# Rebalancing the middle and output-projection phases across the engines, with finer waits on the low halves of z

A Trainium2 kernel in raw Bass, reviewed for correctness before it was run.

## The reference

~~~python
import numpy as np
import jax
import jax.numpy as jnp
def _softmax(x, axis=-1):
    return jax.nn.softmax(x, axis=axis)
def _gelu(x):
    return jax.nn.gelu(x, approximate=True)
def _silu(x):
    return jax.nn.silu(x)
def _sigmoid(x):
    return jax.nn.sigmoid(x)
def _layernorm(x, axis=-1, eps=1e-05):
    m = jnp.mean(x, axis=axis, keepdims=True)
    v = jnp.var(x, axis=axis, keepdims=True)
    return (x - m) / jnp.sqrt(v + eps)
def _scatter_add(tgt, idx, src, axis=0):
    return tgt.at[idx].add(src)
def _segment_sum(src, seg, n):
    return jax.ops.segment_sum(src, seg, n)
kernel_name = 'mk_prb_d1_jaxref_r2_31404b'
def setup_inputs(seed: int=0):
    np.random.seed(seed)
    _w = jnp.asarray
    def _L0_attn_setup():
        import jax, jax.numpy as jnp
        import numpy as np
        D_MODEL = 1024
        NHEAD = 16
        LN_EPS = 1e-05
        key = jax.random.key(seed)
        ks = jax.random.split(key, 6)
        scale = 1.0 / np.sqrt(D_MODEL)
        return {'x': jax.random.normal(ks[0], (4, 2048, D_MODEL), dtype=jnp.float32), 'Wq': jax.random.normal(ks[1], (D_MODEL, D_MODEL), dtype=jnp.float32) * scale, 'Wv': jax.random.normal(ks[2], (D_MODEL, D_MODEL), dtype=jnp.float32) * scale, 'Wg': jax.random.normal(ks[3], (D_MODEL, D_MODEL), dtype=jnp.float32) * scale, 'Wo': jax.random.normal(ks[4], (D_MODEL, D_MODEL), dtype=jnp.float32) * scale, 'beta': jnp.full((NHEAD,), -0.2, dtype=jnp.float32), 'ln_g': jnp.ones((D_MODEL,), dtype=jnp.float32), 'ln_b': jnp.zeros((D_MODEL,), dtype=jnp.float32)}
    _L0_attn_in = _L0_attn_setup()
    def _L0_ffn_setup():
        import jax, jax.numpy as jnp
        import numpy as np
        B, S, D = (1, 512, 1024)
        E, K, F = (64, 8, 384)
        C = 128
        def _moe(x, router_w, w1, v1, w2):
            T = x.shape[0]
            logits = x @ router_w.T
            probs = jax.nn.softmax(logits, axis=-1)
            wts, idx = jax.lax.top_k(probs, K)
            wts = wts / jnp.sum(wts, axis=-1, keepdims=True)
            R = T * K
            e_flat = idx.reshape(-1)
            tok = jnp.arange(R) // K
            order = jnp.argsort(e_flat)
            e_s, tok_s = (e_flat[order], tok[order])
            w_s = wts.reshape(-1)[order]
            counts = jnp.bincount(e_flat, length=E)
            starts = jnp.cumsum(counts) - counts
            pos = jnp.arange(R) - starts[e_s]
            valid = pos < C
            pos_c = jnp.minimum(pos, C - 1)
            xg = jnp.zeros((E, C, D), x.dtype).at[e_s, pos_c].add(jnp.where(valid[:, None], x[tok_s], 0.0))
            h = jax.nn.silu(jnp.einsum('ecd,efd->ecf', xg, w1)) * jnp.einsum('ecd,efd->ecf', xg, v1)
            y = jnp.einsum('ecf,efd->ecd', h, w2)
            yr = y[e_s, pos_c] * jnp.where(valid, w_s, 0.0)[:, None]
            return jnp.zeros((T, D), x.dtype).at[tok_s].add(yr)
        key = jax.random.key(seed)
        k0, k1, k2, k3, k4 = jax.random.split(key, 5)
        return {'hidden_states': jax.random.normal(k0, (B, S, D), jnp.float32), 'router_w': jax.random.normal(k1, (E, D), jnp.float32) * 0.02, 'w1': jax.random.normal(k2, (E, F, D), jnp.float32) * 0.02, 'v1': jax.random.normal(k3, (E, F, D), jnp.float32) * 0.02, 'w2': jax.random.normal(k4, (E, F, D), jnp.float32) * 0.02}
    _L0_ffn_in = _L0_ffn_setup()
    _d = {'L0_attn_x': _L0_attn_in['x'], 'L0_attn_Wq': _L0_attn_in['Wq'], 'L0_attn_Wv': _L0_attn_in['Wv'], 'L0_attn_Wg': _L0_attn_in['Wg'], 'L0_attn_Wo': _L0_attn_in['Wo'], 'L0_attn_beta': _L0_attn_in['beta'], 'L0_attn_ln_g': _L0_attn_in['ln_g'], 'L0_attn_ln_b': _L0_attn_in['ln_b'], 'L0_ffn_router_w': _L0_ffn_in['router_w'], 'L0_ffn_w1': _L0_ffn_in['w1'], 'L0_ffn_v1': _L0_ffn_in['v1'], 'L0_ffn_w2': _L0_ffn_in['w2']}
    _x0 = _d['L0_attn_x']
    _d['L0_attn_x'] = jax.random.normal(jax.random.fold_in(jax.random.key(seed), 1), (4, 1024, 1024), dtype=_x0.dtype)
    del _x0
    return _d
def reference(L0_attn_x, L0_attn_Wq, L0_attn_Wv, L0_attn_Wg, L0_attn_Wo, L0_attn_beta, L0_attn_ln_g, L0_attn_ln_b, L0_ffn_router_w, L0_ffn_w1, L0_ffn_v1, L0_ffn_w2):
    def _L0_attn_ref(x, Wq, Wv, Wg, Wo, beta, ln_g, ln_b):
        import jax, jax.numpy as jnp
        import numpy as np
        D_MODEL = 1024
        NHEAD = 16
        LN_EPS = 1e-05
        B, S, D = x.shape
        H = NHEAD
        Dh = D // H
        q = (x @ Wq).reshape(B, S, H, Dh)
        v = (x @ Wv).reshape(B, S, H, Dh)
        lam = jax.nn.sigmoid(beta)[None, :, None]
        v_t = jnp.moveaxis(v, 1, 0)
        def step(prev, vt):
            new = lam * prev + vt
            return (new, new)
        _, rest = jax.lax.scan(step, v_t[0], v_t[1:])
        states = jnp.concatenate([v_t[:1], rest], axis=0)
        states = jnp.moveaxis(states, 0, 1)
        y = (q * states).reshape(B, S, D)
        mu = jnp.mean(y, axis=-1, keepdims=True)
        var = jnp.var(y, axis=-1, keepdims=True)
        y = (y - mu) * jax.lax.rsqrt(var + LN_EPS) * ln_g + ln_b
        gate = jax.nn.silu(x @ Wg)
        y = y * gate
        return y @ Wo
    def _L0_ffn_ref(hidden_states, router_w, w1, v1, w2):
        import jax, jax.numpy as jnp
        import numpy as np
        B, S, D = (1, 512, 1024)
        E, K, F = (64, 8, 384)
        C = 128
        def _moe(x, router_w, w1, v1, w2):
            T = x.shape[0]
            logits = x @ router_w.T
            probs = jax.nn.softmax(logits, axis=-1)
            wts, idx = jax.lax.top_k(probs, K)
            wts = wts / jnp.sum(wts, axis=-1, keepdims=True)
            R = T * K
            e_flat = idx.reshape(-1)
            tok = jnp.arange(R) // K
            order = jnp.argsort(e_flat)
            e_s, tok_s = (e_flat[order], tok[order])
            w_s = wts.reshape(-1)[order]
            counts = jnp.bincount(e_flat, length=E)
            starts = jnp.cumsum(counts) - counts
            pos = jnp.arange(R) - starts[e_s]
            valid = pos < C
            pos_c = jnp.minimum(pos, C - 1)
            xg = jnp.zeros((E, C, D), x.dtype).at[e_s, pos_c].add(jnp.where(valid[:, None], x[tok_s], 0.0))
            h = jax.nn.silu(jnp.einsum('ecd,efd->ecf', xg, w1)) * jnp.einsum('ecd,efd->ecf', xg, v1)
            y = jnp.einsum('ecf,efd->ecd', h, w2)
            yr = y[e_s, pos_c] * jnp.where(valid, w_s, 0.0)[:, None]
            return jnp.zeros((T, D), x.dtype).at[tok_s].add(yr)
        b, s, d = hidden_states.shape
        x = hidden_states.transpose(1, 0, 2).reshape(s * b, d)
        out = _moe(x, router_w, w1, v1, w2)
        return out.reshape(s, b, d).transpose(1, 0, 2)
    x = L0_attn_x
    xn = _layernorm(x, axis=-1)
    x = x + _L0_attn_ref(xn, L0_attn_Wq, L0_attn_Wv, L0_attn_Wg, L0_attn_Wo, L0_attn_beta, L0_attn_ln_g, L0_attn_ln_b) + _L0_ffn_ref(xn, L0_ffn_router_w, L0_ffn_w1, L0_ffn_v1, L0_ffn_w2)
    return x
_drawn_inputs = setup_inputs
def setup_inputs(seed=0):
    import zlib
    import numpy as np
    out = dict(_drawn_inputs(seed))
    spreads = {'L0_attn_beta': (-0.20000000298023224, 0.6),
     'L0_attn_ln_g': (1.0, 0.2),
     'L0_attn_ln_b': (0.0, 0.1)}
    factors = {'L0_ffn_router_w': 3.898, 'L0_ffn_w1': 3.554, 'L0_ffn_v1': 3.427, 'L0_ffn_w2': 3.444}
    for name, (base, spread) in spreads.items():
        noise = np.random.default_rng([zlib.crc32(name.encode()), seed]).standard_normal(out[name].shape)
        drawn = base * np.exp(spread * noise) if base else spread * noise
        out[name] = jnp.asarray(drawn.astype(out[name].dtype))
    for name, factor in factors.items():
        out[name] = (out[name] * factor).astype(out[name].dtype)
    return out
~~~

## The kernel before

This version passed the check below.

Parts that the change does not touch are left out, as marked.

~~~python
from contextlib import ExitStack
import numpy as np
import concourse.bass as bass
from concourse import mybir
F32 = mybir.dt.float32
F32R = mybir.dt.float32r
I32 = mybir.dt.int32
ALU = mybir.AluOpType
ACT = mybir.ActivationFunctionType
AX_X = mybir.AxisListType.X
P = 128
TB = 512
NT = TB // P
SLOTS = 128
TOPK = 8
SEL = 64
EPB = 9
PIECES = 6
NEG = -3.0e38
EPS = 1e-5
def build(nc, x, proj_w, ew, router, lam_in, g_in, b_in, out, batches, seq, experts):
    D = x.shape[1]
    KC = D // P
    FF = ew.shape[3] * 4 // (KC * 2)
    FC = FF // P
    NTOK = batches * seq
    NB = NTOK // TB
    assert seq == 2 * TB and KC == 8 and experts == (NB - 1) * EPB + 1 and experts <= SEL
    PW = ew.shape[3]
    PK = KC // 4
    assert PW == PK * 2 * FF == FC * (D // 2)
    XW = D + SEL
    HT = 2 * TB * batches
    NPJ = 4 * KC
    RN = 1.0 / D
    ctx = ExitStack()
    with ctx:
        sem_of = {}
        def sem(name):
            sem_of[name] = ctx.enter_context(nc.semaphore(name))
# ... lines 41 to 43 left out
        slab = ctx.enter_context(nc.sbuf_tensor("slab", [P, slab_bytes // 4], F32))
# ... lines 45 to 134 left out
        psX = ctx.enter_context(nc.psum_tensor("psX", [P, 2, TB], F32))
        psH = ctx.enter_context(nc.psum_tensor("psH", [P, 2, TB], F32))
        psY = ctx.enter_context(nc.psum_tensor("psY", [P, 2, TB], F32))
        psA = ctx.enter_context(nc.psum_tensor("psA", [P, 2, TB], F32))
        chunks = lambda ps: ps[:, :, :].rearrange("p a (b c) -> p (a b) c", c=P)
        scratch = nc.dram_tensor("xn_scratch", (NTOK, XW), F32).ap()
# ... lines 141 to 173 left out
        s_pw = [sem(f"s_pw{u}") for u in range(2)]
        s_pwhi, s_pwlo = sem("s_pwhi"), sem("s_pwlo")
        s_pj = sem("s_pj")
        s_vq = sem("s_vq")
        s_go = sem("s_go")
        s_car = sem("s_car")
        s_st0 = sem("s_st0")
        s_sq = sem("s_sq")
        s_sum0 = sem("s_sum0")
        s_sum = sem("s_sum")
        s_smm = sem("s_smm")
        s_col = sem("s_col")
        s_rsy = sem("s_rsy")
        s_tT = sem("s_tT")
        s_t6 = sem("s_t6")
        s_ln = sem("s_ln")
        s_lnT = sem("s_lnT")
        s_l6 = sem("s_l6")
        s_sh = sem("s_sh")
        s_z = sem("s_z")
        s_zhi, s_zlo = sem("s_zhi"), sem("s_zlo")
        s_acc = sem("s_acc")
        s_otf = sem("s_otf")
        s_xnl = sem("s_xnl")
        s_xT = sem("s_xT")
        s_xhi, s_xlo = sem("s_xhi"), sem("s_xlo")
        s_ew = [sem(f"s_ew{u}") for u in range(3)]
        s_ewhi, s_ewlo = sem("s_ewhi"), sem("s_ewlo")
        s_ewu = sem("s_ewu")
        s_gi = sem("s_gi")
        s_g = sem("s_g")
        s_w = sem("s_w")
        s_gT = sem("s_gT")
        s_ghi, s_glo = sem("s_ghi"), sem("s_glo")
        s_si = sem("s_si")
        s_hh = sem("s_hh")
        s_hT = sem("s_hT")
        s_hhi, s_hlo = sem("s_hhi"), sem("s_hlo")
        s_ys = sem("s_ys")
        s_sci = sem("s_sci")
        s_sc = sem("s_sc")
        s_ysf = sem("s_ysf")
        s_passed = sem("s_passed")
        N_PAR = 4
        TKS = 7
        CS = 7
# ... lines 220 to 232 left out
        def each_qvg(eng, body):
            with eng.Fori(0, KC // 2) as mm:
                body(mm)
        def each_out(eng, last, body):
            if last:
                with eng.Fori(0, KC // 2 - 2) as mm:
# ... lines 239 to 251 left out
        def _(sp):
# ... lines 253 to 258 left out
            def load_x(row, u):
                sp.dma_start(xt[:, u, :], x[bass.ds(row, P), :]).then_inc(s_xld[u], 16)
            for u in range(8):
                load_x(row_of(0, u // NT, u % NT), u)
            def copy_x(b):
                sp.dma_start(out[bass.ds(b * TB, TB), :], x[bass.ds(b * TB, TB), :]).then_inc(s_x0, 16)
            def router_pair(pp, more):
                def store(h):
# ... lines 267 to 299 left out
            def load_piece(e, c, n_prev=None):
                if n_prev is not None:
                    sp.wait_ge(s_ewlo, n_prev)
                sp.dma_start(ew_raw[:, c % 3, :], ew[e, c, :, :]).then_inc(s_ew[c % 3], 16)
            def load_rest(e):
                for c in range(3):
# ... lines 306 to 315 left out
            load_proj(1, 3, 2)
            def run(j, e0, last):
                with_e = e0 is not None
                def qvg(mm):
# ... lines 320 to 334 left out
                def outp(mm, loads, splits):
                    if not last:
                        sp.wait_ge(s_xT, 4 * j + mm + 1)
                        sp.dma_start(xn[:, :], scratch[bass.ds((j + 1) * TB + mm * P, P), 0:D]
                                     ).then_inc(s_xnl, 16)
# ... lines 340 to 357 left out
        def _(pool):
# ... lines 359 to 375 left out
            def gather(e):
                pool.tensor_copy(g_idx[:, :], idx[:, bass.ds(e, 1)]).then_inc(s_gi, 1)
                wait_alone(pool, s_gi, e + 1)
                pool.indirect_dma_start(xg[:, :], None, scratch,
                                        bass.IndirectOffsetOnAxis(ap=g_idx[:, 0:1], axis=0)
                                        ).then_inc(s_g, 16)
            def gather_next(e):
                pool.wait_ge(s_gT, e + 1)
                pool.wait_ge(s_w, e + 1)
                gather(e + 1)
            def scatter(e):
                pool.tensor_copy(s_idx[:, :], idx[:, bass.ds(e, 1)]).then_inc(s_sci, 1)
                pool.wait_ge(s_sci, e + 1)
                wait_alone(pool, s_ys, e + 1)
                pool.indirect_dma_start(out, bass.IndirectOffsetOnAxis(ap=s_idx[:, 0:1], axis=0),
                                        ys[:, :], None, compute_op=ALU.add).then_inc(s_sc, 16)
                pool.wait_ge(s_sc, 16 * (e + 1))
                pool.sem_inc(s_ysf, 1)
            def add_sums(j, mm, h):
                i = KC * j + 2 * mm + h
                pool.wait_ge(s_sq, i + 1)
                pool.wait_ge(s_sum, i + 1)
                pool.tensor_tensor(y_sum[:, :], y_sum[:, :], yb[:, 2 * mm + h, :], ALU.add)
                pool.tensor_tensor(q_sum[:, :], q_sum[:, :], sq[:, :], ALU.add).then_inc(s_sum, 1)
            def run(j, e0, last):
                with_e = e0 is not None
                if with_e:
                    wait_alone(pool, s_smm, j)
                pool.memset(y_sum[:, :], 0.0)
                pool.memset(q_sum[:, :], 0.0).then_inc(s_sum0, 1)
                wait_alone(pool, s_sum0, j + 1)
                def qvg(mm):
                    if with_e:
                        gather_next(e0 + mm)
                    add_sums(j, mm, 0)
                    if with_e:
                        scatter(e0 + mm)
                    add_sums(j, mm, 1)
                each_qvg(pool, qvg)
                if with_e:
                    gather_next(e0 + 4)
                pool.wait_ge(s_col, CS * j + 4)
                pool.tensor_tensor(col[:, 4, :], col[:, 3, :], half[:, 0:NT], ALU.pow).then_inc(s_rsy, 1)
                for m in range(KC):
                    if with_e and m == KC // 2:
                        scatter(e0 + 4)
                    pool.wait_ge(s_zhi, KC * j + m + 1)
                    pool.tensor_tensor(z_lo[:, m, :], yb[:, m, :], z_hi[:, m, :].bitcast(F32),
                                       ALU.subtract).then_inc(s_zlo, 1)
                if not with_e:
                    pool.wait_ge(s_x0, 16 * NB)
                def outp(mm, loads, splits):
                    if with_e:
                        gather_next(e0 + 5 + mm)
                        scatter(e0 + 5 + mm)
                    pool.wait_ge(s_go, 16 * j + 8 + 2 * mm + 2 + 2)
                    pool.dma_start(out[bass.ds(j * TB, TB), bass.ds(mm * 2 * P, 2 * P)]
                                   .rearrange("(t p) c -> p t c", p=P), ot[:, :, :],
                                   accum_op=ALU.add).then_inc(s_acc, 16)
                    pool.wait_ge(s_acc, 16 * (4 * j + mm + 1))
                    pool.sem_inc(s_otf, 1)
                each_out(pool, last, outp)
                if not with_e:
                    pool.wait_ge(s_ix, 5)
                    pool.wait_ge(s_wst, 16 * NB * NT)
                    for u in range(8):
                        pool.wait_ge(s_xst[u], 16 * (NB // 2))
                    gather(0)
            phases(pool, run)
            scatter(experts - 1)
        @block.scalar
        def _(act):
# ... lines 448 to 450 left out
            act.wait_ge(s_vconst, 1)
            act.activation(r_hi[:, :, 0:SEL], r_raw[:, :, :], ACT.Copy).then_inc(s_rhi, 1)
            act.wait_ge(s_lnT, 1)
            act.activation(ln6T[:, :, :], chunks(psX), ACT.Copy).then_inc(s_l6, 1)
            def normalize(pp, h):
                act.wait_ge(s_nm, 2 * pp + h + 1)
# ... lines 457 to 460 left out
            def router_block(pp, h, more=True):
                q = 2 * pp + h
                dst = (z_hi, xT_hi)[h]
                for s in range(NT):
                    act.wait_ge(s_pT, NT * q + s + 1)
                    act.activation(dst[:, :, s * P:(s + 1) * P], chunks((psX, psH)[s % 2]),
                                   ACT.Copy).then_inc(s_phi, 1)
                if more:
                    normalize(pp + h, 1 - h)
                act.wait_ge(s_rt, q + 1)
                act.activation(lgT[:, :], psA[0:SEL, 0, :], ACT.Copy).then_inc(s_lgT, 1)
                act.wait_ge(s_shf, q + 1)
                act.activation(ex[:, :, :], shf[:, :, :], ACT.Exp).then_inc(s_ex, 1)
# ... lines 474 to 479 left out
            def proj_hi(n, slot, hf, used):
                act.wait_ge(s_pw[slot], 16 * (hf + 1))
                if used is not None:
                    act.wait_ge(s_pj, used)
                act.activation(pw_hi[:, slot, :, :], pw_raw[:, slot, :, :], ACT.Copy).then_inc(s_pwhi, 1)
            def piece_hi(e, c, used=True):
                act.wait_ge(s_ew[c % 3], 16 * (2 * e + c // 3 + 1))
                if used:
                    act.wait_ge(s_ewu, PIECES * e + c - 2)
                act.activation(ew_hi[:, c % 3, :], ew_raw[:, c % 3, :], ACT.Copy).then_inc(s_ewhi, 1)
            def silu_h(e):
                act.wait_ge(s_ewu, PIECES * e + 4)
                act.activation(sh[:, :], psH[:, 0, 0:FF], ACT.Silu).then_inc(s_si, 1)
            def hT_hi_of(e):
                act.wait_ge(s_hT, e + 1)
                act.activation(hT_hi[:, :, :].rearrange("p f c -> p (f c)"), psX[:, 0, 0:FF],
                               ACT.Copy).then_inc(s_hhi, 1)
            def y_out(e, part=None):
                if part != 1:
                    act.wait_ge(s_w, e + 1)
                    act.wait_ge(s_ysf, e + 1)
                for h in range(2) if part is None else (part,):
                    wait_alone(act, s_ewu, PIECES * e + 5 + h)
                    o = act.activation(ys[:, h * TB:(h + 1) * TB], psY[:, h, :], ACT.Copy,
                                       scale=w_tab[:, bass.ds(e, 1)])
                if part != 0:
                    o.then_inc(s_ys, 1)
            def gT_hi_of(e):
                wait_alone(act, s_g, 16 * (e + 1))
                act.activation(w_tab[:, bass.ds(e, 1)], xg[:, bass.ds(e + D, 1)], ACT.Copy).then_inc(s_w, 1)
                act.wait_ge(s_gT, e + 1)
                act.activation(gT_hi[:, :, :], chunks(psX), ACT.Copy).then_inc(s_ghi, 1)
            def hidden_part(e, c0=3):
                for c in range(c0, PIECES):
                    piece_hi(e, c)
                silu_h(e)
            def square(j, mm, h):
                act.wait_ge(s_vq, 16 * j + 4 * mm + 2 * h + 3)
                act.wait_ge(s_sum, KC * j + 2 * mm + h + 1)
                act.activation(sq[:, :], yb[:, 2 * mm + h, :], ACT.Square).then_inc(s_sq, 1)
            def gate(j, mm, h):
                act.wait_ge(s_pj, n1(j, mm, 3 * h + 2) + 1)
                act.activation(gb[:, 2 * mm + h, :], psA[:, h, :], ACT.Silu).then_inc(s_go, 1)
            def rows6(j):
                act.wait_ge(s_tT, j + 1)
                act.activation(tok6T[:, :], psA[:, 1, :], ACT.Copy).then_inc(s_t6, 1)
            def z_his(j, i):
                for m in (2 * i, 2 * i + 1):
                    act.wait_ge(s_z, 2 * KC * j + 4 * i + 3 + m % 2)
                    act.activation(z_hi[:, m, :], yb[:, m, :], ACT.Copy).then_inc(s_zhi, 1)
            def out_copy(j, mm, w):
                act.wait_ge(s_pj, n2(j, mm, w) + 1)
# ... lines 532 to 539 left out
            def run(j, e0, last):
                with_e = e0 is not None
                def qvg(mm):
                    e = None if not with_e else e0 + mm
                    S = lambda a: proj_hi(None, a % 2, half1(j, mm, a), n1(j, mm, a) - 1)
                    S(2)
                    S(3)
                    if with_e:
                        hT_hi_of(e)
                        piece_hi(e + 1, 0)
                    square(j, mm, 0)
                    gate(j, mm, 0)
                    S(4)
                    if with_e:
                        y_out(e)
                        piece_hi(e + 1, 1)
                        piece_hi(e + 1, 2)
                        gT_hi_of(e + 1)
                    S(5)
                    S(6)
                    square(j, mm, 1)
                    gate(j, mm, 1)
                    S(7)
                    if with_e:
                        hidden_part(e + 1)
                each_qvg(act, qvg)
                if with_e:
                    e = e0 + 4
                    hT_hi_of(e)
                    piece_hi(e + 1, 0)
                    y_out(e, 0)
                rows6(j)
                if with_e:
                    y_out(e, 1)
                    gT_hi_of(e + 1)
                    piece_hi(e + 1, 1)
                z_his(j, 0)
                if with_e:
                    piece_hi(e + 1, 2)
                z_his(j, 1)
                if with_e:
                    piece_hi(e + 1, 3)
                z_his(j, 2)
                z_his(j, 3)
                if with_e:
                    hidden_part(e + 1, c0=4)
                def outp(mm, loads, splits):
                    e = None if not with_e else e0 + 5 + mm
                    if with_e:
                        hT_hi_of(e)
                        piece_hi(e + 1, 0)
                    out_copy(j, mm, 0)
                    if with_e:
                        y_out(e)
                        gT_hi_of(e + 1)
                    if not last:
                        act.wait_ge(s_xT, 4 * j + mm + 2)
                        act.activation(xT_hi[:, :, bass.ds(mm * P, P)], chunks(psH), ACT.Copy).then_inc(s_xhi, 1)
                    if with_e:
                        piece_hi(e + 1, 1)
                        piece_hi(e + 1, 2)
                    if splits:
                        proj_hi(None, 0, half2(j, mm + 1), n2(j, mm, 1) + 1)
                        proj_hi(None, 1, half2(j, mm + 1), n2(j, mm, 1) + 1)
                    out_copy(j, mm, 1)
                    if with_e:
                        hidden_part(e + 1)
                each_out(act, last, outp)
                if not with_e:
                    for c in range(3):
                        piece_hi(0, c, used=False)
                    gT_hi_of(0)
                    hidden_part(0)
            phases(act, run)
            hT_hi_of(experts - 1)
            y_out(experts - 1)
        @block.vector
        def _(dve):
            dve.sem_inc(s_vq, 1)
            dve.memset(r_hi[:, :, :].bitcast(F32), 0.0)
            dve.memset(r_lo[:, :, :].bitcast(F32), 0.0)
            dve.memset(carry[:, :], 0.0).then_inc(s_car, 1)
            dve.memset(idx[:, :], 0)
            dve.memset(ones[:, :], 1.0)
            dve.memset(half[:, :], -0.5)
            dve.memset(wt[:, :, :, :], 0.0)
            for b in range(NB):
                dve.memset(keep[:, b:b + 1], float(b % 2))
# ... lines 628 to 639 left out
            for r in (0, 2):
                dve.tensor_copy(six[:, :, :, r], hi)
            dve.tensor_tensor(six[:, :, :, 1], ln2[:, :, :], hi, ALU.subtract).then_inc(s_ln, 1)
            dve.wait_ge(s_rhi, 1)
            dve.tensor_tensor(r_lo[:, :, 0:SEL], r_raw[:, :, :], r_hi[:, :, 0:SEL].bitcast(F32),
                              ALU.subtract).then_inc(s_rlo, 1)
            def norm_block(pp, h):
                q = 2 * pp + h
# ... lines 648 to 661 left out
            def lows(pp, h):
                dst, hi = ((z_lo, z_hi), (xT_lo, xT_hi))[h]
                for s in range(NT):
                    dve.wait_ge(s_phi, NT * (2 * pp + h) + s + 1)
                    c = slice(s * P, (s + 1) * P)
                    dve.tensor_tensor(dst[:, :, c], chunks((psX, psH)[s % 2]), hi[:, :, c].bitcast(F32),
                                      ALU.subtract).then_inc(s_plo, 1)
            def top8_of(pp, h):
                q = 2 * pp + h
                E = experts
# ... lines 672 to 680 left out
                dve.tensor_tensor(shf[:, :, :], lg[:, :, :], m8[:, :, 0:1].to_broadcast([P, NT, SEL]),
                                  ALU.subtract).then_inc(s_shf, 1)
                for s in range(NT):
                    o = dve.match_replace(rep[:, s, 0:E], m8[:, s, :], lg[:, s, 0:E], NEG)
# ... lines 685 to 720 left out
            def extract(src, into, n, steps, copied):
                dve.max(top8[0:src.shape[0], :], src).then_inc(steps, 1)
                dve.wait_ge(steps, 2 * n + 1)
                dve.tensor_copy(into[:, bass.ds(n * 8, 8)], top8[0:src.shape[0], :]).then_inc(copied, 1)
                dve.match_replace(src, top8[0:src.shape[0], :], src, -1.0).then_inc(steps, 1)
                wait_alone(dve, steps, 2 * n + 2)
            def proj_lo(n, slot):
                dve.wait_ge(s_pwhi, n + 1)
                dve.tensor_tensor(pw_lo[:, slot, :, :], pw_raw[:, slot, :, :], pw_hi[:, slot, :, :].bitcast(F32),
                                  ALU.subtract).then_inc(s_pwlo, 1)
            def piece_lo(e, c):
                dve.wait_ge(s_ewhi, PIECES * e + c + 1)
                dve.tensor_tensor(ew_lo[:, c % 3, :], ew_raw[:, c % 3, :], ew_hi[:, c % 3, :].bitcast(F32),
                                  ALU.subtract).then_inc(s_ewlo, 1)
            def hidden(e):
                dve.wait_ge(s_si, e + 1)
                dve.tensor_tensor(hh[:, :], psH[:, 1, 0:FF], sh[:, :], ALU.mult).then_inc(s_hh, 1)
            def hidden_part(e, c0=3):
                for c in range(c0, PIECES):
                    piece_lo(e, c)
                hidden(e)
            def hT_lo_of(e):
                dve.wait_ge(s_hhi, e + 1)
                dve.tensor_tensor(hT_lo[:, :, :].rearrange("p f c -> p (f c)"), psX[:, 0, 0:FF],
                                  hT_hi[:, :, :].rearrange("p f c -> p (f c)").bitcast(F32),
                                  ALU.subtract).then_inc(s_hlo, 1)
            def gT_lo_of(e):
                dve.wait_ge(s_ghi, e + 1)
                dve.tensor_tensor(gT_lo[:, :, :], chunks(psX), gT_hi[:, :, :].bitcast(F32),
                                  ALU.subtract).then_inc(s_glo, 1)
            def scan(j, mm, h):
                m = 2 * mm + h
                dve.wait_ge(s_pj, n1(j, mm, 3 * h) + 1)
                dve.tensor_tensor_scan(st[:, :], lam[:, bass.ds(m, 1)].to_broadcast([P, TB]), psA[:, h, :],
                                       start[:, bass.ds(m, 1)], ALU.mult, ALU.add).then_inc(s_vq, 1)
            def times_q(j, mm, h):
                m = 2 * mm + h
                dve.wait_ge(s_pj, n1(j, mm, 3 * h + 1) + 1)
                dve.wait_ge(s_vq, 16 * j + 4 * mm + 2 * h + 2)
                dve.tensor_tensor(yb[:, m, :], psA[:, 1 - h, :], st[:, :], ALU.mult).then_inc(s_vq, 1)
                dve.tensor_copy(carry[:, bass.ds(m, 1)], st[:, TB - 1:TB]).then_inc(s_car, 1)
            def z_of(j, i):
                pair = (2 * i, 2 * i + 1)
# ... lines 764 to 767 left out
                for m in pair:
                    dve.wait_ge(s_z, 2 * KC * j + 4 * i + 1 + m % 2)
                    dve.tensor_tensor(yb[:, m, :], yb[:, m, :], gb[:, m, :], ALU.mult).then_inc(s_z, 1)
            def token_var(j):
                own = lambda i: dve.wait_ge(s_col, CS * j + i)
# ... lines 773 to 777 left out
                own(2)
                dve.tensor_tensor(col[:, 2, :], col[:, 1, :], col[:, 2, :], ALU.subtract).then_inc(s_col, 1)
                own(3)
                dve.tensor_scalar(col[:, 3, :], col[:, 2, :], 0.0, EPS, ALU.max, ALU.add).then_inc(s_col, 1)
            def token_six(j):
# ... lines 783 to 790 left out
                for r in range(2):
                    dve.tensor_copy(six[:, :, :, r], hi)
                dve.tensor_tensor(six[:, :, :, 2], col[:, 0:2, :], hi, ALU.subtract).then_inc(s_col, 1)
            for n in range(2):
                proj_lo(n, n)
            def run(j, e0, last):
# ... lines 797 to 804 left out
                def qvg(mm):
                    e = None if not with_e else e0 + mm
                    S = lambda a: proj_lo(n1(j, mm, a), a % 2)
                    def round_(r):
                        if not with_e:
                            extract(keys[:, :], l1, 4 * mm + r, s_ext, s_l1)
                    round_(0)
# ... lines 812 to 816 left out
                    if with_e:
                        hT_lo_of(e)
                        piece_lo(e + 1, 0)
                    round_(2)
                    S(4)
                    if with_e:
                        piece_lo(e + 1, 1)
                        piece_lo(e + 1, 2)
                        gT_lo_of(e + 1)
                    round_(3)
                    scan(j, mm, 1)
                    S(5)
                    times_q(j, mm, 1)
                    S(6)
                    S(7)
                    if with_e:
                        hidden_part(e + 1)
                each_qvg(dve, qvg)
                token_var(j)
                if with_e:
                    e = e0 + 4
                    hT_lo_of(e)
                    piece_lo(e + 1, 0)
                else:
                    dve.wait_ge(s_l1, SLOTS // 8)
                    dve.tensor_copy(l2[:, 0:SLOTS], l1[0:SEL, :]).then_inc(s_lf, 1)
                token_six(j)
                z_of(j, 0)
                if with_e:
                    gT_lo_of(e + 1)
                    piece_lo(e + 1, 1)
                z_of(j, 1)
                if with_e:
                    piece_lo(e + 1, 2)
                z_of(j, 2)
                if with_e:
                    piece_lo(e + 1, 3)
                z_of(j, 3)
                if with_e:
                    hidden_part(e + 1, c0=4)
                if not with_e:
                    dve.wait_ge(s_l2, 16)
                    dve.wait_ge(s_lf, 1)
                def outp(mm, loads, splits):
                    if with_e:
                        e = e0 + 5 + mm
                        hT_lo_of(e)
                        piece_lo(e + 1, 0)
                        gT_lo_of(e + 1)
                    else:
                        for r in range(4):
                            extract(l2[:, :], lf, 4 * mm + r, s_mrg, s_lf)
                    if not last:
                        dve.wait_ge(s_xhi, 4 * j + mm + 1)
                        c = bass.ds(mm * P, P)
                        dve.tensor_tensor(xT_lo[:, :, c], chunks(psH), xT_hi[:, :, c].bitcast(F32),
                                          ALU.subtract).then_inc(s_xlo, 1)
                    if with_e:
                        piece_lo(e + 1, 1)
                        piece_lo(e + 1, 2)
                    if splits:
                        proj_lo(n2(j, mm, 2), 0)
                        proj_lo(n2(j, mm, 3), 1)
                    if with_e:
                        hidden_part(e + 1)
                each_out(dve, last, outp)
                if not with_e:
                    own = lambda i: dve.wait_ge(s_ix, i)
                    dve.wait_ge(s_lfT, 1)
                    dve.tensor_scalar(ka[:, :], psX[:, 0, 0:SEL], -1.0, float(2 * HT), ALU.mult,
                                      ALU.add).then_inc(s_ix, 1)
                    own(1)
                    dve.tensor_scalar(kb[:, :], ka[:, :], batches - 1, seq.bit_length() - 1, ALU.bitwise_and,
                                      ALU.logical_shift_left).then_inc(s_ix, 1)
                    own(2)
                    dve.tensor_scalar(kc[:, :], ka[:, :], HT - 1, batches.bit_length() - 1, ALU.bitwise_and,
                                      ALU.logical_shift_right).then_inc(s_ix, 1)
                    own(3)
                    dve.tensor_tensor(idx[:, 0:experts], kb[:, 0:experts], kc[:, 0:experts],
                                      ALU.add).then_inc(s_ix, 2)
                    for c in range(3):
                        piece_lo(0, c)
                    gT_lo_of(0)
                    hidden_part(0)
            phases(dve, run)
            hT_lo_of(experts - 1)
        @block.tensor
        def _(pe):
            def three(dst, l_hi, l_lo, r_hi_, r_lo_, first, last):
                pe.matmul(dst, l_hi, r_hi_, start=first, stop=False)
                pe.matmul(dst, l_hi, r_lo_, start=False, stop=False)
                return pe.matmul(dst, l_lo, r_hi_, start=False, stop=last)
            pe.wait_ge(s_const, 5)
            pe.wait_ge(s_vconst, 1)
# ... lines 911 to 943 left out
                    o = pe.transpose(psY[:, 0, s * P:(s + 1) * P], mk[:, s, :], ident[:, :])
                o.then_inc(s_mT, 1)
            def proj(n, bank, slot, hi, lo):
                pe.wait_ge(s_pwlo, n + 1)
                for k in range(KC):
                    o = three(psA[:, bank, :], pw_hi[:, slot, k, :], pw_lo[:, slot, k, :], hi[:, k, :],
                              lo[:, k, :], k == 0, k == KC - 1)
                o.then_inc(s_pj, 1)
            def qvg_proj(j, mm, a):
                vq = {0: 0, 2: 1, 3: 2, 5: 3}
                go = {0: -1, 1: 0, 4: 1}
                if a in vq:
                    pe.wait_ge(s_vq, 16 * j + 4 * mm + vq[a] + 1)
                if a in go:
                    pe.wait_ge(s_go, 16 * j + 2 * mm + go[a] + 2)
                proj(n1(j, mm, a), a % 2, a % 2, xT_hi, xT_lo)
            def out_proj(j, mm, w, tiles=(0, 1)):
                if 0 not in tiles:
                    pass
                elif w == 0:
                    pe.wait_ge(s_go, 16 * j + 7 + 2 * mm + 2)
                    pe.wait_ge(s_zlo, KC * (j + 1))
                    pe.wait_ge(s_pwlo, n2(j, mm, 1) + 1)
                else:
                    pe.wait_ge(s_go, 16 * j + 8 + 2 * mm + 2)
                for t in tiles:
                    c = slice((2 * w + t) * P, (2 * w + t + 1) * P)
                    for k in range(KC):
                        o = three(psA[:, w, t * 2 * P:(t + 1) * 2 * P], z_hi[:, k, c], z_lo[:, k, c],
                                  pw_hi[:, :, k, :], pw_lo[:, :, k, :], k == 0, k == KC - 1)
                if 1 in tiles:
                    o.then_inc(s_pj, 1)
            def gather_turn(e):
                pe.wait_ge(s_g, 16 * (e + 1))
                for k in range(KC):
                    o = pe.transpose(psX[:, k // 4, (k % 4) * P:(k % 4 + 1) * P], xg[:, k * P:(k + 1) * P],
                                     ident[:, :])
                o.then_inc(s_gT, 1)
            def hidden_mm(e, parts=range(4)):
                for c in parts:
                    if c == 0:
                        pe.wait_ge(s_glo, e + 1)
                    pe.wait_ge(s_ewlo, PIECES * e + c + 1)
                    for kk in range(PK):
                        k = PK * c + kk
                        for w in range(2):
                            cols = slice((2 * kk + w) * FF, (2 * kk + w + 1) * FF)
                            o = three(psH[:, w, 0:FF], gT_hi[:, k, :], gT_lo[:, k, :], ew_hi[:, c % 3, cols],
                                      ew_lo[:, c % 3, cols], k == 0, k == KC - 1)
                    o.then_inc(s_ewu, 1)
            def hidden_turn(e):
# ... lines 995 to 997 left out
                o.then_inc(s_hT, 1)
            def output_mm(e, halves=range(2)):
                for h in halves:
                    if h == 0:
                        pe.wait_ge(s_hlo, e + 1)
                    c = 4 + h
                    pe.wait_ge(s_ewlo, PIECES * e + c + 1)
                    for f in range(FC):
                        cols = slice(f * TB, (f + 1) * TB)
# ... lines 1007 to 1031 left out
            def run(j, e0, last):
                with_e = e0 is not None
                if with_e:
                    wait_alone(pe, s_xlo, 4 * j)
                def qvg(mm):
                    e = None if not with_e else e0 + mm
                    qvg_proj(j, mm, 0)
                    qvg_proj(j, mm, 1)
                    if with_e:
                        hidden_turn(e)
                    qvg_proj(j, mm, 2)
                    if with_e:
                        output_mm(e)
                        gather_turn(e + 1)
                    qvg_proj(j, mm, 3)
                    qvg_proj(j, mm, 4)
                    qvg_proj(j, mm, 5)
                    if with_e:
                        hidden_mm(e + 1)
                each_qvg(pe, qvg)
                e = None if not with_e else e0 + 4
                token_sums(j)
                if with_e:
                    hidden_turn(e)
                    output_mm(e, (0,))
                token_turn(j)
                if with_e:
                    output_mm(e, (1,))
                shifts(j, 0)
                if with_e:
                    gather_turn(e + 1)
                    hidden_mm(e + 1, (0,))
                for i in range(1, 4):
                    shifts(j, i)
                    if with_e:
                        hidden_mm(e + 1, (i,))
                def outp(mm, loads, splits):
                    out_proj(j, mm, 0)
                    if with_e:
                        e = e0 + 5 + mm
                        hidden_turn(e)
                        out_proj(j, mm, 1, (0,))
                        output_mm(e)
                        gather_turn(e + 1)
                    if not last:
                        pe.wait_ge(s_xnl, 16 * (4 * j + mm + 1))
                        for k in range(KC):
                            o = pe.transpose(psH[:, k // 4, (k % 4) * P:(k % 4 + 1) * P],
                                             xn[:, k * P:(k + 1) * P], ident[:, :])
                        o.then_inc(s_xT, 1)
                    out_proj(j, mm, 1, (1,) if with_e else (0, 1))
                    if with_e:
                        if not last:
                            pe.wait_ge(s_xlo, 4 * j + mm + 1)
                        hidden_mm(e + 1)
                each_out(pe, last, outp)
                if not with_e:
                    pe.wait_ge(s_lf, 1 + SLOTS // 8)
                    pe.transpose(psX[:, 0, 0:SEL], lf[:, :], ident[0:SEL, 0:SEL]).then_inc(s_lfT, 1)
                    pe.wait_ge(s_ix, 5)
                    gather_turn(0)
                    hidden_mm(0)
            phases(pe, run)
            hidden_turn(experts - 1)
            output_mm(experts - 1)
def kernel(L0_attn_x, L0_attn_Wq, L0_attn_Wv, L0_attn_Wg, L0_attn_Wo, L0_attn_beta, L0_attn_ln_g,
           L0_attn_ln_b, L0_ffn_router_w, L0_ffn_w1, L0_ffn_v1, L0_ffn_w2):
    import concourse.bacc as bacc
    from concourse.bass_utils import run_bass_kernel_spmd
    B, S, D = L0_attn_x.shape
    E, F, _ = L0_ffn_w1.shape
    K, H = D // P, L0_attn_beta.shape[0]
    NB = B * S // TB
    cut = lambda w: np.asarray(w).reshape(K, P, K, P).transpose(2, 1, 0, 3)
    vqg = np.stack([cut(L0_attn_Wv), cut(L0_attn_Wq), cut(L0_attn_Wg)], axis=1).reshape(3 * K, P, K * P)
# ... lines 1107 to 1121 left out
    aps = {n: nc.dram_tensor(n + "_dram", a.shape, F32, kind="ExternalInput").ap() for n, a in arrays.items()}
    out = nc.dram_tensor("out_dram", (B * S, D), F32, kind="ExternalOutput").ap()
# ... lines 1124 to 1128 left out
~~~

## The change

The change shortens the stretch between the token statistics and the output projection. One expert-weight low half moves from Vector to Pool, and the last z low half moves from Pool to Vector with its own semaphore `s_zlo7`. The output projection may begin once six z chunks are split, and waits for the last two just before using them. In each output step the next block's transposes move ahead of the expert output work, so that `xT` is ready sooner and the separate `s_xlo` wait is no longer needed.

~~~diff
--- before.py
+++ after.py
@@ -191,8 +191,9 @@
         s_l6 = sem("s_l6")
         s_sh = sem("s_sh")
         s_z = sem("s_z")
         s_zhi, s_zlo = sem("s_zhi"), sem("s_zlo")
+        s_zlo7 = sem("s_zlo7")
         s_acc = sem("s_acc")
         s_otf = sem("s_otf")
         s_xnl = sem("s_xnl")
         s_xT = sem("s_xT")
@@ -415,14 +416,20 @@
                 if with_e:
                     gather_next(e0 + 4)
                 pool.wait_ge(s_col, CS * j + 4)
                 pool.tensor_tensor(col[:, 4, :], col[:, 3, :], half[:, 0:NT], ALU.pow).then_inc(s_rsy, 1)
-                for m in range(KC):
-                    if with_e and m == KC // 2:
-                        scatter(e0 + 4)
+                if with_e:
+                    e = e0 + 5
+                    pool.wait_ge(s_ewhi, PIECES * e + 2)
+                    pool.wait_ge(s_ewlo, PIECES * e + 1)
+                    pool.tensor_tensor(ew_lo[:, 1, :], ew_raw[:, 1, :], ew_hi[:, 1, :].bitcast(F32),
+                                       ALU.subtract).then_inc(s_ewlo, 1)
+                for m in range(KC - 1):
                     pool.wait_ge(s_zhi, KC * j + m + 1)
                     pool.tensor_tensor(z_lo[:, m, :], yb[:, m, :], z_hi[:, m, :].bitcast(F32),
                                        ALU.subtract).then_inc(s_zlo, 1)
+                if with_e:
+                    scatter(e0 + 4)
                 if not with_e:
                     pool.wait_ge(s_x0, 16 * NB)
                 def outp(mm, loads, splits):
                     if with_e:
@@ -566,14 +573,14 @@
                 if with_e:
                     e = e0 + 4
                     hT_hi_of(e)
                     piece_hi(e + 1, 0)
+                rows6(j)
+                if with_e:
                     y_out(e, 0)
-                rows6(j)
-                if with_e:
+                    piece_hi(e + 1, 1)
                     y_out(e, 1)
                     gT_hi_of(e + 1)
-                    piece_hi(e + 1, 1)
                 z_his(j, 0)
                 if with_e:
                     piece_hi(e + 1, 2)
                 z_his(j, 1)
@@ -586,25 +593,27 @@
                 def outp(mm, loads, splits):
                     e = None if not with_e else e0 + 5 + mm
                     if with_e:
                         hT_hi_of(e)
-                        piece_hi(e + 1, 0)
-                    out_copy(j, mm, 0)
-                    if with_e:
-                        y_out(e)
-                        gT_hi_of(e + 1)
                     if not last:
                         act.wait_ge(s_xT, 4 * j + mm + 2)
                         act.activation(xT_hi[:, :, bass.ds(mm * P, P)], chunks(psH), ACT.Copy).then_inc(s_xhi, 1)
                     if with_e:
+                        piece_hi(e + 1, 0)
+                    out_copy(j, mm, 0)
+                    if with_e:
+                        y_out(e)
+                        gT_hi_of(e + 1)
                         piece_hi(e + 1, 1)
                         piece_hi(e + 1, 2)
                     if splits:
                         proj_hi(None, 0, half2(j, mm + 1), n2(j, mm, 1) + 1)
                         proj_hi(None, 1, half2(j, mm + 1), n2(j, mm, 1) + 1)
+                    if with_e:
+                        piece_hi(e + 1, 3)
                     out_copy(j, mm, 1)
                     if with_e:
-                        hidden_part(e + 1)
+                        hidden_part(e + 1, c0=4)
                 each_out(act, last, outp)
                 if not with_e:
                     for c in range(3):
                         piece_hi(0, c, used=False)
@@ -835,24 +844,28 @@
                 token_var(j)
                 if with_e:
                     e = e0 + 4
                     hT_lo_of(e)
-                    piece_lo(e + 1, 0)
                 else:
                     dve.wait_ge(s_l1, SLOTS // 8)
                     dve.tensor_copy(l2[:, 0:SLOTS], l1[0:SEL, :]).then_inc(s_lf, 1)
                 token_six(j)
+                if with_e:
+                    piece_lo(e + 1, 0)
                 z_of(j, 0)
                 if with_e:
                     gT_lo_of(e + 1)
-                    piece_lo(e + 1, 1)
                 z_of(j, 1)
                 if with_e:
+                    dve.wait_ge(s_ewlo, PIECES * (e + 1) + 2)
                     piece_lo(e + 1, 2)
                 z_of(j, 2)
                 if with_e:
                     piece_lo(e + 1, 3)
                 z_of(j, 3)
+                dve.wait_ge(s_zhi, KC * (j + 1))
+                dve.tensor_tensor(z_lo[:, KC - 1, :], yb[:, KC - 1, :], z_hi[:, KC - 1, :].bitcast(F32),
+                                  ALU.subtract).then_inc(s_zlo7, 1)
                 if with_e:
                     hidden_part(e + 1, c0=4)
                 if not with_e:
                     dve.wait_ge(s_l2, 16)
@@ -860,10 +873,8 @@
                 def outp(mm, loads, splits):
                     if with_e:
                         e = e0 + 5 + mm
                         hT_lo_of(e)
-                        piece_lo(e + 1, 0)
-                        gT_lo_of(e + 1)
                     else:
                         for r in range(4):
                             extract(l2[:, :], lf, 4 * mm + r, s_mrg, s_lf)
                     if not last:
@@ -871,8 +882,10 @@
                         c = bass.ds(mm * P, P)
                         dve.tensor_tensor(xT_lo[:, :, c], chunks(psH), xT_hi[:, :, c].bitcast(F32),
                                           ALU.subtract).then_inc(s_xlo, 1)
                     if with_e:
+                        piece_lo(e + 1, 0)
+                        gT_lo_of(e + 1)
                         piece_lo(e + 1, 1)
                         piece_lo(e + 1, 2)
                     if splits:
                         proj_lo(n2(j, mm, 2), 0)
@@ -961,15 +974,19 @@
                 if 0 not in tiles:
                     pass
                 elif w == 0:
                     pe.wait_ge(s_go, 16 * j + 7 + 2 * mm + 2)
-                    pe.wait_ge(s_zlo, KC * (j + 1))
+                    pe.wait_ge(s_zlo, (KC - 1) * j + KC - 2)
                     pe.wait_ge(s_pwlo, n2(j, mm, 1) + 1)
                 else:
                     pe.wait_ge(s_go, 16 * j + 8 + 2 * mm + 2)
                 for t in tiles:
                     c = slice((2 * w + t) * P, (2 * w + t + 1) * P)
                     for k in range(KC):
+                        if w == 0 and t == 0 and k == KC - 2:
+                            pe.wait_ge(s_zlo, (KC - 1) * (j + 1))
+                        if w == 0 and t == 0 and k == KC - 1:
+                            pe.wait_ge(s_zlo7, j + 1)
                         o = three(psA[:, w, t * 2 * P:(t + 1) * 2 * P], z_hi[:, k, c], z_lo[:, k, c],
                                   pw_hi[:, :, k, :], pw_lo[:, :, k, :], k == 0, k == KC - 1)
                 if 1 in tiles:
                     o.then_inc(s_pj, 1)
@@ -1059,31 +1076,31 @@
                     output_mm(e, (1,))
                 shifts(j, 0)
                 if with_e:
                     gather_turn(e + 1)
-                    hidden_mm(e + 1, (0,))
                 for i in range(1, 4):
                     shifts(j, i)
                     if with_e:
-                        hidden_mm(e + 1, (i,))
+                        hidden_mm(e + 1, (i - 1,))
+                if with_e:
+                    hidden_mm(e + 1, (3,))
                 def outp(mm, loads, splits):
                     out_proj(j, mm, 0)
                     if with_e:
                         e = e0 + 5 + mm
                         hidden_turn(e)
-                        out_proj(j, mm, 1, (0,))
-                        output_mm(e)
-                        gather_turn(e + 1)
                     if not last:
                         pe.wait_ge(s_xnl, 16 * (4 * j + mm + 1))
                         for k in range(KC):
                             o = pe.transpose(psH[:, k // 4, (k % 4) * P:(k % 4 + 1) * P],
                                              xn[:, k * P:(k + 1) * P], ident[:, :])
                         o.then_inc(s_xT, 1)
-                    out_proj(j, mm, 1, (1,) if with_e else (0, 1))
-                    if with_e:
-                        if not last:
-                            pe.wait_ge(s_xlo, 4 * j + mm + 1)
+                    out_proj(j, mm, 1, (0,))
+                    if with_e:
+                        output_mm(e)
+                        gather_turn(e + 1)
+                    out_proj(j, mm, 1, (1,))
+                    if with_e:
                         hidden_mm(e + 1)
                 each_out(pe, last, outp)
                 if not with_e:
                     pe.wait_ge(s_lf, 1 + SLOTS // 8)
~~~

## The check

The check is the build for the chip, then a run in the instruction-level simulator with its race detector on. The run must end, and the outputs must be finite and agree with the reference within bounds. The ways it can end:

A. it passes
B. a data race: two accesses to the same memory (SBUF, PSUM or DRAM) that nothing orders, a PSUM bank conflict among them
C. a semaphore race: a wait that different increments can meet, or an increment or clear that is not ordered with a wait and can change what the wait sees
D. deadlock or hang: instructions wait on each other for ever, whether the build finds the cycle, the simulator stops, or the run times out
E. NaN or inf turns up in an output or on the way
F. wrong values: finite, but they differ from the reference by more than the check allows
G. a read of memory that was never written or still holds another tile's data, or an access out of bounds
H. the build refuses the kernel: no space, an operand or instruction that the hardware rules do not allow, or a check of the builder such as low-precision accumulation
I. the chip stops the program with an error

## The review, before the run

**Least trusted place: psA bank 0 at the start of `out_proj(j, 0, 0)`.** The old wait, `pe.wait_ge(s_zlo, KC * (j + 1))`, did two jobs. It said that all of z_lo was written. It also said that Vector had finished every read of the shift products in PSUM, because z_lo follows z_hi, which follows `z_of`.

The body of `shifts` is not shown, but elimination places its output in psA:
- psH holds the open `hidden_mm` accumulation between calls.
- psX is overwritten by `gather_turn(e + 1)` right after `shifts(j, 0)`, with only a wait on `s_g`.
- psY still holds `output_mm(e, (1,))`, and `shifts(j, i)` gets no expert index to wait on.

Each call makes two [P, 512] fp32 results, so it fills both banks of psA.

Counts for the new wait, `(KC - 1) * j + KC - 2` = 7j+6:
- `s_zlo` = 7j+6 means Pool has done chunk 5.
- Chunk 5 needs `s_zhi` at 8j+6, and that z_hi needs `s_z` at 16j+12, the last step of pair 2.
- Vector's read of the shift for m = 6 is the step that brings `s_z` to 16j+13. Nothing in the chain covers it.

The other waits before the first matmul do not cover it either:
- `s_go` at 16j+9 counts gate copies.
- `s_pwlo` at `n2(j, 0, 1) + 1` was met by `S(7)` at the end of qvg.
- `hidden_mm(e + 1, (3,))` waits for `piece_lo(e + 1, 3)`, which Vector issues before `z_of(j, 3)`.

So at k = 0 PE writes `psA[:, 0, 0:256]` while Vector's read of that bank for m = 6 is unordered. The waits at `KC - 2` and `KC - 1` protect the z_lo operands, but they come after the bank has been written. At j = 0 there is no expert work between, so the gap is already there. The Trainium skill's PSUM page treats a TensorE write with a VectorE access on the same bank and quadrant as a collision. In simulated time the read probably lands first, so values may survive. A detector that looks for ordering would still report it. Bank 1 is safe, since w = 1 follows the `s_zlo7` wait.

**Checked and found safe**
- `s_ewlo` now has two incrementers, but they are chained. Vector reaches 6e+1, Pool waits for it and makes 6e+2, and Vector waits for 6e+2 before piece 2. Pool's read of `ew_raw[:, 1, :]` is over before 6e+2, so a refill gated on that count is safe.
- `ew_lo[:, 1, :]` reuse: `s_ewhi` ≥ 6e+2 follows `s_ewu` ≥ 6e-1, so PE has finished the previous piece 4.
- `z_lo[:, 7, :]`: Vector waits for `s_zhi` 8(j+1), and PE waits for `s_zlo7` j+1. The previous block's PE reads are ordered through `s_pj`.
- `s_zlo`: seven increments per block, with PE waits at 7j+6 and 7(j+1), consistent over all j.
- psH: the transposes follow `hidden_turn(e)`, which needs `s_hh`. The dropped `s_xlo` wait is covered, because `gT_lo_of(e + 1)` now follows the xT_lo subtraction on Vector and `hidden_mm` waits for `s_glo`.
- psX and psY: `s_hlo`, `s_glo` and the order of `y_out` before `gT_hi_of` still protect them.
- Deadlock: Pool's new wait needs `piece_hi(e0+5, 1)`, hence `output_mm(e0+4, (0,))` and `rows6`; neither needs z_lo. `piece_hi(e + 1, 3)` before `out_copy(j, mm, 1)` needs hidden part 0, which does not need that output copy. The later `scatter(e0 + 4)` still precedes the `s_ysf` wait in `y_out(e0+5)`.
- Shapes, dtypes and split arithmetic are unchanged, and Pool touches only SBUF.

Chances: A 13%, B 78%, C 3%, D 3%, E 0.5%, F 1.5%, G 0.5%, H 0.4%, I 0.1%.

Forecast: B

## The result

The version failed with a data race.

~~~text
PsumBankConflict: PSUM bank conflict (core 0): PE WRITE(psA) and the earlier DVE READ(psA) both use PSUM bank 6, partitions 0-31, and nothing orders them: the earlier instruction is DVE instruction #415 and engine PE is only synchronized with DVE instructions through #414. Two engines may not access one 2048-byte PSUM bank within the same 32-partition quadrant at the same time, reads included and whether or not their bytes overlap (here partitions 0-127 on DVE and 0-127 on PE): the bank is one single-ported RAM per partition and the hardware does not arbitrate. On trn2 the NEFF runs to completion and NRT reports TRAINIUM_NC_ERROR_TYPE_PSUM_COLLISION (NRT_EXEC_COMPLETED_WITH_ERR, code 1004), a colliding read can return corrupted data and a colliding Activation or DVE write is mostly dropped; measured for every pairing of a PE write, an Activation read or write and a DVE read or write in one block, clean across quadrants and across banks. Order the two with a semaphore wait, or put them on different banks. (neuron-cc's scheduler fences such pairs, in a pass concourse does not run; Tile serializes the accesses to each PSUM bank.)
Prior Instruction I-3545 : DVE TensorScalarPtr wait:S[s_sh]>=7 out=[dt.float32@yb_66_set+3072:[[4096, 128], [1, 512]]] in=[dt.float32@yb_66_set+3072:[[4096, 128], [1, 512]], dt.float32@ln_g_52_set+6:[[8, 128], [1, 1]], dt.float32@psA_set:[[1024, 128], [1, 512]]] op0=AluOpType.mult reverse0=False op1=AluOpType.add reverse1=False apply_transpose=False is_tensor_scalar_addr=False is_scalar_tensor_tensor=True is_tensor_tensor_scan=False negate_second_output=False  update:S[s_z]++1
Current Instruction I-4798 :  PE Matmult wait:S[s_pwlo]>=R[PE_tmp_4795] out=[dt.float32@psA_set:[[1024, 128], [1, 256]]] in=[dt.float32r@pw_hi_71_set:[[2048, 128], [1024, 2], [1, 128]], dt.float32r@z_hi_69_set:[[4096, 128], [1, 128]]] start_tensor_calc=True stop_tensor_calc=False tile_size=(128, 128) tile_position=(0, 0) 
~~~

## The repair

A later version passed the same check. Against the failing version:

~~~diff
--- before.py
+++ after.py
@@ -969,18 +969,19 @@
                     pe.wait_ge(s_vq, 16 * j + 4 * mm + vq[a] + 1)
                 if a in go:
                     pe.wait_ge(s_go, 16 * j + 2 * mm + go[a] + 2)
                 proj(n1(j, mm, a), a % 2, a % 2, xT_hi, xT_lo)
             def out_proj(j, mm, w, tiles=(0, 1)):
                 if 0 not in tiles:
                     pass
                 elif w == 0:
                     pe.wait_ge(s_go, 16 * j + 7 + 2 * mm + 2)
+                    pe.wait_ge(s_z, 2 * KC * j + 2 * KC - 3)
                     pe.wait_ge(s_zlo, (KC - 1) * j + KC - 2)
                     pe.wait_ge(s_pwlo, n2(j, mm, 1) + 1)
                 else:
                     pe.wait_ge(s_go, 16 * j + 8 + 2 * mm + 2)
                 for t in tiles:
                     c = slice((2 * w + t) * P, (2 * w + t + 1) * P)
                     for k in range(KC):
                         if w == 0 and t == 0 and k == KC - 2:
                             pe.wait_ge(s_zlo, (KC - 1) * (j + 1))
~~~

## Why

**The fault.** The change replaced `pe.wait_ge(s_zlo, KC * (j + 1))` with `pe.wait_ge(s_zlo, (KC - 1) * j + KC - 2)`. The old wait ordered the z_lo operands. It also ordered PE's first output-projection write to psA behind Vector's last reads of the shift products held there. The change kept the first service, split into later waits, and dropped the second.

**The two instructions.** The prior one is a Vector operation that multiplies by `ln_g` and adds psA. Its yb offset is 3072 elements, which is 6 × 512, and its `ln_g` offset is 6, so it is chunk m = 6. Its wait `S[s_sh]>=7` fits the seventh shift of block j = 0. It reads the start of psA. With two banks each for psX, psH and psY allocated first, that is bank 6.

The current one is a Matmult with `start_tensor_calc=True`. It writes 256 columns at the start of psA, from z_hi at offset 0. That is `out_proj` with w = 0, t = 0, k = 0, the first write after the loosened wait.

**The counts.** Vector raises `s_z` four times per pair of chunks: two psA reads, then two multiplications by `gb`. At j = 0:
- Pair 2 ends at `s_z` = 12. In pair 3 the read for m = 6 makes 13, the read for m = 7 makes 14, and the products make 15 and 16.
- The loosened wait asks for `s_zlo` = 6, so Pool has done chunk 5.
- Chunk 5 needs `s_zhi` = 6. The last `z_hi` among those waits for `s_z` at 4 × 2 + 3 + 1 = 12.

PE is therefore ordered after step 12 and not after step 13. The tool says the same: PE is synchronised "through #414" and the read is #415. That #414 is step 12 fits the printed order, but lines 764 to 767 are left out.

The old count of 8 led through chunk 7 and `s_z` = 16, past both reads. The new waits at `KC - 2` and `KC - 1` come after k = 0 has already written the bank, so they cannot help.

PE's other waits add nothing. `s_go` counts Scalar's gate and output copies, and the `s_pwlo` count asked for at `mm` = 0 stands for weight halves split in qvg.

**The repair.** Its one line, `pe.wait_ge(s_z, 2 * KC * j + 2 * KC - 3)`, waits for 16j + 13. That is exactly the completion of the m = 6 read, and it stands before the first w = 0 matmul. It cures the fault and does not merely silence the checker, because the write now follows the read in every block. For later trips of `outp` in the same block the count is already met.

The read for m = 7 needs no such line if it uses bank 1, as the alternation suggests. Bank 1 is first written by w = 1. On PE that follows the `s_zlo7` wait, which in turn follows `s_zhi` at 8(j + 1) and `s_z` at 16j + 16.

The rest of the change stayed in the version that passed: the moves between Pool and Vector, `s_zlo7`, the new order in `outp` and the dropped `s_xlo` wait.

**Not settled.** The run stopped at this report, so no later block was judged. From the code the same gap exists for j ≥ 1: `hidden_mm(e + 1, (3,))` waits only for `piece_lo(e + 1, 3)`, which precedes `z_of(j, 3)` on Vector. The message shows the read earlier and unordered. It does not show that the two overlapped, or that any value was wrong.

## On a chip

It could do harm, if PE catches up with the read. The Trainium skill's PSUM page says that a TensorE write and a VectorE read of one bank and quadrant at the same time raise `PSUM_COLLISION` (status 1004) and that the read mostly returns wrong data; by the code, a write that came wholly first would replace the first 256 columns of the m = 6 shift product. No run shown says whether a chip's timing would bring the two together.

## The review in hindsight

The forecast was right in letter, place and reason. The deciding step was to ask what else the removed wait had guaranteed: "The old wait, `pe.wait_ge(s_zlo, KC * (j + 1))`, did two jobs." The review then followed the new count 7j+6 back through `s_zhi` to `s_z` at 16j+12 and set it against the m = 6 read at 16j+13. The report names the same read and the same first matmul, at j = 0, where the review said the gap already existed.

The body of `shifts` is left out, and the review found psA by ruling out the other three PSUM tensors; the report's `psA_set` input confirms it. The review also saw that the later waits at `KC - 2` and `KC - 1` guard only operands, and that a read landing first in simulated time would still be reported. No real flaw shows.

## What to carry to other kernels

When a wait is lowered to an earlier count or split into finer ones, list everything the old count implied through the whole chain of engines, above all the release of the PSUM bank about to be written. Per-chunk waits placed inside an accumulation loop protect its inputs, but the first matmul already takes the output bank. Trace the new count back to the last reader of that bank and compare the numbers; if it falls even one step short, wait on that reader's own semaphore, at the count its read raises.
